# A change to a kernel

A Trainium2 kernel in raw Bass for eight cores. Each change is traced through the code before it is run; then its result is given, and at the end why.

## The inputs

From the reference program:

~~~python
kernel_name = 'mk_prb_d1_jaxref_2048_5bef3d'
def setup_inputs(seed: int = 0):
    np.random.seed(seed)
    _w = jnp.asarray
    def _L0_attn_setup():
        import jax, jax.numpy as jnp
        import numpy as np
        B, S, D = (2, 2048, 2048)
        H, NOPE, ROPE, VD, LORA = (16, 128, 64, 128, 512)
        GS, BASE = (128, 10000.0)
        def _fp4_fakequant(w):
            wt = w.T
            K, N = wt.shape
            g = wt.reshape(K // GS, GS, N)
            amax = jnp.clip(jnp.max(jnp.abs(g), axis=1, keepdims=True), 1e-08, None)
            ws = jnp.clip(g / amax * 6.0, -6.0, 6.0)
            q = jnp.round(ws * 2.0)
            deq = q / 2.0 * (amax / 6.0)
            return deq.reshape(K, N)
        def _apply_rope(x, cos, sin):
            xe, xo = (x[..., ::2], x[..., 1::2])
            re = xe * cos - xo * sin
            ro = xo * cos + xe * sin
            return jnp.stack([re, ro], axis=-1).reshape(x.shape)
        key = jax.random.key(seed)
        ks = jax.random.split(key, 6)
        std = 0.02
        x = jax.random.normal(ks[0], (B, S, D), dtype=jnp.float32)
        wq = _fp4_fakequant(jax.random.normal(ks[1], (H * (NOPE + ROPE), D), dtype=jnp.float32) * std)
        wkv_a = _fp4_fakequant(jax.random.normal(ks[2], (LORA + ROPE, D), dtype=jnp.float32) * std)
        wkv_b = _fp4_fakequant(jax.random.normal(ks[3], (H * (NOPE + VD), LORA), dtype=jnp.float32) * std)
        wo = _fp4_fakequant(jax.random.normal(ks[4], (D, H * VD), dtype=jnp.float32) * std)
        return {'x': x, 'wq': wq, 'wkv_a': wkv_a, 'wkv_b': wkv_b, 'wo': wo}
    _L0_attn_in = _L0_attn_setup()
    def _L0_ffn_setup():
        import jax, jax.numpy as jnp
        import numpy as np
        B, T, D, F, E, K = (2, 1024, 2048, 768, 16, 2)
        key = jax.random.key(seed)
        k0, k1, k2, k3, k4 = jax.random.split(key, 5)
        scale = 0.02
        return {'x': jax.random.normal(k0, (B, T, D), dtype=jnp.float32), 'router_w': jax.random.normal(k1, (D, E), dtype=jnp.float32) * scale, 'gate_w': jax.random.normal(k2, (E, D, F), dtype=jnp.float32) * scale, 'up_w': jax.random.normal(k3, (E, D, F), dtype=jnp.float32) * scale, 'down_w': jax.random.normal(k4, (E, F, D), dtype=jnp.float32) * scale}
    _L0_ffn_in = _L0_ffn_setup()
    _d = {
        "L0_attn_x": _L0_attn_in["x"],
        "L0_attn_wq": _L0_attn_in["wq"],
        "L0_attn_wkv_a": _L0_attn_in["wkv_a"],
        "L0_attn_wkv_b": _L0_attn_in["wkv_b"],
        "L0_attn_wo": _L0_attn_in["wo"],
        "L0_ffn_router_w": _L0_ffn_in["router_w"],
        "L0_ffn_gate_w": _L0_ffn_in["gate_w"],
        "L0_ffn_up_w": _L0_ffn_in["up_w"],
        "L0_ffn_down_w": _L0_ffn_in["down_w"],
    }
    _x0 = _d["L0_attn_x"]
    _d["L0_attn_x"] = jax.random.normal(jax.random.fold_in(jax.random.key(seed), 1), (8, 2048, 2048), dtype=_x0.dtype)
    del _x0
    return _d
~~~

## The kernel

This version passes the check below. Parts that the changes do not touch are left out, as marked.

~~~python
import numpy as np
from contextlib import ExitStack
import concourse.bass as bass
import concourse.mybir as mybir
from concourse.bass_utils import run_bass_kernel_spmd
F32 = mybir.dt.float32
BF16 = mybir.dt.bfloat16
I32 = mybir.dt.int32
AF = mybir.ActivationFunctionType
ALU = mybir.AluOpType
AX = mybir.AxisListType
S = 2048
D = 2048
H = 16
# ... lines 15 to 21 left out
ND = 16
NFC = 6
SCALE = float(1.0 / np.sqrt(NOPE + ROPE))
MAGIC = 12582912.0
TWO_PI = 6.283185307179586
CW1 = 6.28125
# ... lines 28 to 37 stand in the diff
NW = 6
NGU = 3
NDR = 3
# ... lines 41 to 45 left out
def slot_n(s):
    return CBIG if s < NBIG else 128
def row_tiles(s):
    return [(0, 128), (128, 128), (256, CBIG - 256)] if s < NBIG else [(0, 128)]
def slot_row(s):
    return s * CBIG if s < NBIG else SROW0 + (s - NBIG) * 128
TAIL_AT, TAIL_N = 256, CBIG - 256
def slot_tiles(s, dc):
    if s >= NBIG:
        return [0]
    return [0, 128, TAIL_AT] if dc % 2 else [0, 128]
def n_aux(u):
    return {"K": 1, "V": 1, "G": 2, "X": 2}[u[0]] if u[0] != "D" else len(slot_tiles(u[1], u[2]))
STEPS = [(h, g, i) for h in range(H) for g in range(4) for i in range(4)]
def kv_units(st):
# ... lines 61 to 63 left out
    if h + 1 < H and k >= 8 and k % 2 == 0:
        out.append(("K", h + 1, (k - 8) // 2))
    if h % 2 == 1 and h + 1 < H and k < 8:
        out.append(("V", (h + 1) // 2, k))
    return out
def unit_cost(u):
    big = u[1] < NBIG
    if u[0] == "G":
        return 4.5 if big else 2.0
    if u[0] == "X":
# ... lines 74 to 82 left out
    moe = [("X", SEQ[0], tl) for tl in range(len(row_tiles(SEQ[0])))]
# ... lines 84 to 110 left out
AUX = {}
# ... lines 112 to 118 left out
XU = [u for u in ORDER if u[0] == "X"]
# ... lines 120 to 144 left out
def pair_no(G, k):
    h, g = divmod(G, 4)
# ... lines 147 to 159 stand in the diff
def schedule():
    streams = {
        "S": [("S", h, g, i, c) for h, g, i in STEPS for c in range(g + 1)],
        "T": [("T", G, k) for G in range(4 * H) for k in range(pairs(G))],
        "O": [("O", G, k) for G in range(4 * H) for k in range(pairs(G))],
# ... lines 165 to 168 left out
    free = {"PE": 0.0, "ACT": 0.0, "DVE": 0.0}
    order = {"PE": [], "ACT": [], "DVE": []}
    waiting = {"ACT": [], "DVE": []}
    moves = []
    loads = [0.0]
    work = {"S": 0.0, "U": 0.0}
    def pe_work(x):
        if x[0] == "S":
# ... lines 177 to 186 left out
    def weights_at(what, big, span):
        t = max(loads[0], free["PE"] + 1.2) + (span if big else 0.3)
# ... lines 189 to 232 left out
                o = last_aux(("X", u[1], len(row_tiles(u[1])) - 1))
# ... lines 234 to 239 left out
    def then(x):
        if x[0] == "S":
# ... lines 242 to 259 left out
        elif x[0] == "O":
            if x == last_pair(x[1]):
                waiting["ACT"].append((("oS", x[1]), ("oS", x[1]), 0.6, [x]))
        else:
            _, u, b = x
            a, big = AUX[u] + b, u[0] in "KV" or u[1] < NBIG
            if u[0] == "X":
                m = row_tiles(u[1])[u[2]][1] / 128
                waiting["ACT" if b else "DVE"].append((("E", a), ("E", u, b), (1.0 if b else 0.68) * m + 0.02, [x]))
                if b and X_NO[u] + NXR < len(XU):
# ... lines 270 to 276 stand in the diff
                else:
                    waiting["DVE"].append((("E", a), ("E", u, 1), w, [x, ("E", a - 1)]))
                    if G_NO[u] + NGU < len(GU):
                        weights_at(("gu", G_NO[u] + NGU), GU[G_NO[u] + NGU][1] < NBIG, 8.5)
            else:
                waiting["ACT"].append((("E", a), ("E", u, b), 0.6, [x]))
                if u[0] == "D" and b == n_aux(u) - 1:
                    j = D_NO[u]
                    for f in ([j] if u[1] >= NBIG else [] if u[2] % 2 == 0 else [j - 1, j]):
                        if f + NDR < len(DU):
                            weights_at(("dd", f + NDR), DU[f + NDR][1] < NBIG, 6.5)
# ... lines 288 to 291 left out
    while any(at[k] < len(streams[k]) for k in streams) or waiting["ACT"] or waiting["DVE"]:
        best = None
        for e in ("ACT", "DVE"):
            kinds = set()
            for op in waiting[e]:
                r = ready(op[3]) if op[1][0] not in kinds else None
                kinds.add(op[1][0])
                if r is not None:
                    start = max(r, free[e])
# ... lines 301 to 303 left out
        for k in streams:
            if at[k] < len(streams[k]):
                r = ready(needs(streams[k][at[k]]))
                if r is not None:
                    heads[k] = max(r, free["PE"])
        if heads and (best is None or min(heads.values()) < best[0]):
            now = min(heads.values())
            able = [k for k in heads if heads[k] <= now + 0.05]
            scores, units = work["S"] / total["S"], work["U"] / total["U"]
            if "S" in able and scores <= units:
                k = "S"
# ... lines 315 to 318 left out
            elif "U" in able and (units <= scores + 0.004 or "S" not in able):
                k = "U"
            else:
                k = "S"
# ... lines 323 to 326 left out
            free["PE"] = now + pe_work(x)
            end[x] = free["PE"]
            order["PE"].append(x)
# ... lines 330 to 335 stand in the diff
            free[e] = start + op[2]
            end[op[0]] = free[e]
# ... lines 338 to 345 stand in the diff
PE_ORDER, ACT_ORDER, DVE_ORDER, SP_ORDER, SPAN = schedule()
def build_nc():
    nc = bass.Bass("TRN2", target_bir_lowering=False)
    x = nc.dram_tensor("x", [S, D], F32, kind="ExternalInput").ap()
    wq = nc.dram_tensor("wq", [24, 128, 2048], F32, kind="ExternalInput").ap()
# ... lines 351 to 357 left out
    out = nc.dram_tensor("out", [S, D], F32, kind="ExternalOutput").ap()
    xn_d = nc.dram_tensor("xn_d", [S, D], BF16).ap()
    xs_d = nc.dram_tensor("xs_d", [ROWS, D], BF16).ap()
    ys_d = nc.dram_tensor("ys_d", [ROWS, D], BF16).ap()
    qn_d = nc.dram_tensor("qn_d", [H, 128, S], BF16).ap()
    qr_d = nc.dram_tensor("qr_d", [H // 2, 128, S], BF16).ap()
    o_d = nc.dram_tensor("o_d", [4, 128, H * 512], BF16).ap()
    with ExitStack() as Gs:
        EG = Gs.enter_context
        def sem(name):
            return EG(nc.semaphore(name))
        def sems(name, n):
            return [EG(nc.semaphore(f"{name}{k}")) for k in range(n)]
        s_inv, s_id, s_pc, s_tidx, s_zt = sem("inv"), sem("ident"), sem("pconst"), sem("tidx"), sem("zt")
        s_xt, s_xst, s_xr = sems("xt", 3), sems("xst", 4), sems("xr", 2)
        s_zero, s_sc = sem("zero"), sems("sc", 2)
        s_w, s_rwl = sems("w", NW), sem("rwl")
        s_var, s_rstd, s_xn, s_tp, s_xte = sem("var"), sem("rstd"), sem("xn"), sem("tp"), sem("xte")
        s_rt, s_q, s_qe, s_sw, s_rot = sem("rt"), sem("q"), sem("qe"), sem("sw"), sem("rot")
        s_args, s_tab, s_M, s_rk, s_e2, s_pos = (sem("args"), sem("tab"), sem("M"), sem("rk"),
                                                 sem("e2"), sem("pos"))
        s_rows = sem("rows")
        s_dlt, s_qst, s_qrst = sem("dlt"), sems("qst", 2), sem("qrst")
        s_endA, s_endB, s_stored = sem("endA"), sem("endB"), sem("stored")
        s_S, s_max, s_exp, s_dif, s_d, s_norm = (sem("S"), sem("max"), sem("exp"), sem("dif"),
                                                 sem("d"), sem("norm"))
        s_T, s_Te, s_av, s_oe = sem("T"), sem("Te"), sem("av"), sem("oe")
# ... lines 385 to 391 stand in the diff
        s_W, s_fin, s_base, s_tile = sem("W"), sem("fin"), sem("base"), sem("tile")
        cT = EG(nc.sbuf_tensor("cT", [128, 4 * 2048], BF16))
        kr = EG(nc.sbuf_tensor("kr", [128, 2048], BF16))
        guring = [EG(nc.sbuf_tensor(f"guring{k}", [128, 4096], BF16)) for k in range(NGU)]
        xT = [EG(nc.sbuf_tensor(f"xT{k}", [128, ND * CBIG], BF16)) for k in range(2)]
# ... lines 397 to 399 left out
        kT0 = EG(nc.sbuf_tensor("kT0", [128, 2048], BF16))
        qn0 = EG(nc.sbuf_tensor("qn0", [128, 2048], BF16))
        vS0 = EG(nc.sbuf_tensor("vS0", [128, NT * 256], BF16))
        oT0 = [kT0[:, h * 512:(h + 1) * 512] for h in range(4)] + [qn0[:, h * 512:(h + 1) * 512] for h in range(4)] \
# ... lines 404 to 413 left out
        with ExitStack() as As:
            EA = As.enter_context
# ... lines 416 to 422 stand in the diff
            qst = [vS0[:, 0:2048], ddring[2][:, 0:2048]]
            qrst = vS0[:, 2048:4096]
            qA = [EA(nc.sbuf_tensor(f"qA{k}", [128, 512], BF16)) for k in range(2)]
            rt1 = EA(nc.sbuf_tensor("rt1", [128, 512], F32))
            rt2 = EA(nc.sbuf_tensor("rt2", [128, 512], F32))
            inv = EA(nc.sbuf_tensor("inv", [128, 2], F32))
            eps = EA(nc.sbuf_tensor("eps", [128, 1], F32))
            stat = EA(nc.sbuf_tensor("stat", [128, 24], F32))
            mv = [EA(nc.sbuf_tensor(f"mv{k}", [128, 2], F32)) for k in range(3)]
            rs = [EA(nc.sbuf_tensor(f"rs{k}", [128, 1], F32)) for k in range(3)]
            swapM = EA(nc.sbuf_tensor("swapM", [128, 128], BF16))
            strictU = EA(nc.sbuf_tensor("strictU", [128, 128], BF16))
            onesM = EA(nc.sbuf_tensor("onesM", [128, 128], BF16))
# ... lines 436 to 442 stand in the diff
            lg = EA(nc.sbuf_tensor("lg", [128, 256], F32))
            oh1 = EA(nc.sbuf_tensor("oh1", [128, 256], F32))
            oh2 = EA(nc.sbuf_tensor("oh2", [128, 256], F32))
            tA = EA(nc.sbuf_tensor("tA", [128, 256], F32))
            tB = EA(nc.sbuf_tensor("tB", [128, 256], F32))
            tC = EA(nc.sbuf_tensor("tC", [128, 256], F32))
            Mb = EA(nc.sbuf_tensor("Mb", [128, 256], BF16))
            tot = EA(nc.sbuf_tensor("tot", [128, 256], F32))
            inc = EA(nc.sbuf_tensor("inc", [128, 256], F32))
            rank = lg
            v16 = [EA(nc.sbuf_tensor(f"v16_{k}", [128, 16], F32)) for k in range(24)]
            m1, m2, kk, dlt, e2 = v16[0], v16[1], v16[2], v16[3], v16[4]
            psT = [EA(nc.psum_tensor(f"psTA{k}", [128, 1024], BF16)) for k in range(2)]
            psR = EA(nc.psum_tensor("psR", [128, 512], F32))
# ... lines 457 to 465 stand in the diff
                for m in range(5):
                    front.append(("L", nb, m))
# ... lines 468 to 473 left out
            def rot_no(hp, nb):
                return 4 + 4 * hp + nb
            @block.sync
            def _(sy):
# ... lines 478 to 496 left out
                sy.sem_inc(s_endA, 1)
            @block.gpsimd
            def _(g):
# ... lines 500 to 502 left out
                g.affine_select(out=ident[:], in_=ident[:], compare_op=ALU.not_equal, fill=1.0, base=0,
                                pattern=[[-1, 128]], channel_multiplier=1).then_inc(s_id, 1)
# ... lines 505 to 513 left out
                g.affine_select(out=identNeg[:], in_=identNeg[:], compare_op=ALU.not_equal, fill=NEG_BIG,
                                base=0, pattern=[[-1, 128]], channel_multiplier=1)
                g.affine_select(out=upperT[:], in_=upperT[:], compare_op=ALU.is_ge, fill=1.0, base=0,
                                pattern=[[-1, 128]], channel_multiplier=1)
                g.affine_select(out=strictU[:], in_=strictU[:], compare_op=ALU.is_gt, fill=0.0, base=0,
                                pattern=[[1, 128]], channel_multiplier=-1)
                g.drain()
                for half in range(2):
                    lo = half * 64
                    g.affine_select(out=swapM[:, lo:lo + 32], in_=swapM[:, lo:lo + 32],
                                    compare_op=ALU.not_equal, fill=1.0, base=-(lo + 32),
                                    pattern=[[-1, 32]], channel_multiplier=1)
                    g.affine_select(out=swapM[:, lo + 32:lo + 64], in_=swapM[:, lo + 32:lo + 64],
                                    compare_op=ALU.not_equal, fill=1.0, base=-lo,
                                    pattern=[[-1, 32]], channel_multiplier=1)
                g.iota(evi[:], pattern=[[0, 16], [1, 16]], base=0, channel_multiplier=0,
                       allow_small_or_imprecise_dtypes=True)
                g.iota(rev[:], pattern=[[0, 16], [-1, 16]], base=16, channel_multiplier=0,
# ... lines 532 to 538 stand in the diff
                g.memset(seg[:].rearrange("p (e t) -> p e t", t=16)[:, :, 0:1], 0.0)
                g.drain().then_inc(s_pc, 1)
                g.wait_ge(s_xn, 1)
                g.dma_start(rwb[:], rw).then_inc(s_rwl, 16)
                for k in range(5):
                    g.wait_ge(s_xn, 1 + k // 2)
                    g.dma_start(wring[k][:], wkva[k]).then_inc(s_w[k], 16)
                g.wait_ge(s_xn, 9)
                g.dma_start(wring[5][:], wq[0]).then_inc(s_w[5], 16)
                g.dma_start(wkb[0][:], wkvb[0]).then_inc(s_wkb[0], 16)
                g.wait_ge(s_xn, NT)
                g.iota(xt[0][:], pattern=[[1, 2048]], base=0, channel_multiplier=0,
                       allow_small_or_imprecise_dtypes=True).then_inc(s_tidx, 1)
                tile = 0
                for n in range(NW, 29):
                    old = n - NW
                    g.wait_ge(s_q, 15 + old + 1 if old < 5 else q_no(old - 5, 3) + 1)
                    g.dma_start(wring[n % NW][:], wq[n - 5]).then_inc(s_w[n % NW], 16)
                    if n >= 14 and tile < NT:
# ... lines 558 to 560 left out
                        for i in (tile, tile + 1):
                            g.wait_ge(s_xr[i % 2], 16 * (i // 2 + 1))
                            g.indirect_dma_start(
                                out=xs_d, out_offset=bass.IndirectOffsetOnAxis(ap=pos1[:, i:i + 1], axis=0),
                                in_=xnb[i % 2], in_offset=None).then_inc(s_sc[i % 2], 16)
                            g.indirect_dma_start(
                                out=xs_d, out_offset=bass.IndirectOffsetOnAxis(ap=pos2[:, i:i + 1], axis=0),
# ... lines 568 to 580 left out
                g.sem_inc(s_endA, 1)
            @block.tensor
            def _(t):
                t.wait_ge(s_id, 1)
                for f in front:
# ... lines 586 to 607 left out
                    else:
# ... lines 609 to 614 left out
                        for dc in range(ND):
                            ii = t.matmul(psQ[n % 4][:], wring[m][:, dc * 128:(dc + 1) * 128],
                                          xnt(dc, nb * 512, 512), start=(dc == 0), stop=(dc == ND - 1))
                        ii.then_inc(s_q, 1)
                def swap_key(nb):
                    t.wait_ge(s_rot, nb)
                    t.matmul(psW_[:], swapM[:], kr[:, nb * 512:(nb + 1) * 512], start=True,
                             stop=True).then_inc(s_sw, 1)
                def swap_q(k, nb):
                    t.wait_ge(s_qe, q_no(k, nb) + 1)
                    t.wait_ge(s_rot, rot_no(CB[k][1], nb))
                    t.matmul(psW_[:], swapM[:], qA[nb % 2][:], start=True, stop=True).then_inc(s_sw, 1)
                t.wait_ge(s_pc, 1)
                for k, (kind, idx) in enumerate(CB):
                    n = 5 + k
                    t.wait_ge(s_w[n % NW], 16 * (n // NW + 1))
                    for nb in range(4):
                        t.wait_ge(s_qe, q_no(k, nb) - 3)
                        for dc in range(ND):
                            ii = t.matmul(psQ[q_no(k, nb) % 4][:], wring[n % NW][:, dc * 128:(dc + 1) * 128],
# ... lines 635 to 638 left out
                        if kind == "r" and nb >= 1:
                            swap_q(k, nb - 1)
                        if k >= 1 and CB[k - 1][0] == "r" and nb == 0:
                            swap_q(k - 1, 3)
                    if k == 2:
# ... lines 644 to 650 stand in the diff
                def rstd(i):
                    a.wait_ge(s_var, i + 1)
# ... lines 653 to 656 left out
                for f in front:
                    if f[0] == "T":
                        i = f[1]
                        for half in range(2):
# ... lines 661 to 663 left out
                            a.activation(dst, psT[half][:].rearrange("p (dc c) -> p dc c", c=128),
                                         AF.Copy).then_inc(s_xte, 1)
                        if i + 1 < NT:
                            rstd(i + 1)
                    elif f[0] == "L":
# ... lines 669 to 673 left out
                        a.activation(dst, psQ[n % 4][:], AF.Copy).then_inc(s_qe, 1)
# ... lines 675 to 679 left out
                for k, (kind, idx) in enumerate(CB):
                    for nb in range(4):
                        n = q_no(k, nb)
                        a.wait_ge(s_q, n + 1)
                        if kind == "n":
                            if nb == 0 and idx >= 2:
                                a.wait_ge(s_qst[idx % 2], 16 * (idx // 2))
                            a.activation(qst[idx % 2][:, nb * 512:(nb + 1) * 512], psQ[n % 4][:], AF.Copy,
                                         scale=SCALE).then_inc(s_qe, 1)
                        else:
                            a.wait_ge(s_rot, rot_no(idx, nb) - 1)
                            a.activation(qA[nb % 2][:], psQ[n % 4][:], AF.Copy,
                                         scale=SCALE).then_inc(s_qe, 1)
                        if nb == 2 and k >= 1 and CB[k - 1][0] == "r":
                            a.wait_ge(s_rot, rot_no(CB[k - 1][1], 3) + 1)
                            a.dma_start(qr_d[CB[k - 1][1]], qrst).then_inc(s_qrst, 16)
                    if kind == "n":
                        a.wait_ge(s_qe, q_no(k, 3) + 1)
                        a.dma_start(qn_d[idx], qst[idx % 2]).then_inc(s_qst[idx % 2], 16)
# ... lines 699 to 709 stand in the diff
                def stats(i):
                    v.wait_ge(s_xt[i % 3], 16 * (i // 3 + 1))
# ... lines 712 to 724 left out
                def over_t(col):
                    return col[:].unsqueeze(1).to_broadcast([128, 16, 16])
                def over_e(col):
                    return col[:].unsqueeze(2).to_broadcast([128, 16, 16])
# ... lines 729 to 773 left out
                v.tensor_reduce(out=m2[:], in_=te(tC[:]), axis=AX.X, op=ALU.max)
                v.drain()
                v.tensor_tensor(out=dlt[:], in0=m2[:], in1=m1[:], op=ALU.subtract).then_inc(s_dlt, 1)
                v.tensor_tensor(out=te(tA[:]), in0=te(tC[:]), in1=over_e(m2), op=ALU.is_equal)
                v.drain()
                v.tensor_tensor(out=tB[:], in0=tA[:], in1=rev[:], op=ALU.mult)
                v.drain()
                v.tensor_reduce(out=kk[:], in_=te(tB[:]), axis=AX.X, op=ALU.max)
# ... lines 782 to 786 left out
                for nb in range(4):
# ... lines 788 to 792 left out
                    v.tensor_tensor(out=kr[:, ks], in0=rt1[:], in1=rt2[:], op=ALU.add).then_inc(s_rot, 1)
# ... lines 794 to 800 left out
                cnt, Fn, rem, hi, gr0, hi2, lo = v16[5:12]
                SF, SA, SB, bst, idx_, grt, cc = v16[12:19]
                sst, T_, B1, Dl, x1 = v16[19:24]
                v.tensor_copy(cnt[:].unsqueeze(2), inc[:].rearrange("p (e t) -> p e t", t=16)[:, :, 15:16])
# ... lines 805 to 815 stand in the diff
                v.tensor_tensor(out=rem[:], in0=cnt[:], in1=T_[:], op=ALU.subtract)
                v.drain()
# ... lines 818 to 823 left out
                v.tensor_tensor_scan(out=SF[:], data0=one16[:], data1=Fn[:], initial=0.0,
# ... lines 825 to 830 left out
                v.tensor_tensor(out=bst[:], in0=SF[:], in1=Fn[:], op=ALU.subtract)
# ... lines 832 to 841 left out
                v.scalar_tensor_tensor(out=grt[:], in0=idx_[:], scalar=float(NBIG), in1=gr0[:],
# ... lines 843 to 925 left out
                for hp in range(H // 2):
                    for nb in range(4):
                        qs = slice(nb * 512, (nb + 1) * 512)
                        v.wait_ge(s_sw, rot_no(hp, nb) + 1)
                        if nb == 0 and hp >= 1:
                            v.wait_ge(s_qrst, 16 * hp)
# ... lines 932 to 934 left out
                        v.tensor_tensor(out=qrst[:, qs], in0=rt1[:], in1=rt2[:], op=ALU.add).then_inc(s_rot, 1)
                v.drain().then_inc(s_endA, 1)
        with ExitStack() as Bs:
            EB = Bs.enter_context
# ... lines 939 to 941 left out
            qr = [EB(nc.sbuf_tensor(f"qr{k}", [128, 2048], BF16)) for k in range(2)]
            Pg = [EB(nc.sbuf_tensor(f"Pg{k}", [128, 4 * 2048], BF16)) for k in range(2)]
            PT = EB(nc.sbuf_tensor("PT", [128, NT * 512], BF16))
            oS = [EB(nc.sbuf_tensor(f"oS{k}", [128, 512], BF16)) for k in range(2)]
# ... lines 946 to 951 left out
            hT = [EB(nc.sbuf_tensor(f"hT{k}", [128, NFC * CBIG], BF16)) for k in range(2)]
            th = [EB(nc.sbuf_tensor(f"th{k}", [128, CBIG], F32)) for k in range(2)]
            tg = [EB(nc.sbuf_tensor(f"tg{k}", [128, CBIG], F32)) for k in range(2)]
# ... lines 955 to 957 left out
            psO = EB(nc.psum_tensor("psO", [128, 512], F32))
            psX = [EB(nc.psum_tensor(f"psX{k}", [128, 512], F32)) for k in range(NX)]
            psXb = [psX[k][:].bitcast(BF16) for k in range(NX)]
            def xT_half(s, tl, half):
                n, (off, m) = slot_n(s), row_tiles(s)[tl]
                return xT[SEQ_NO[s] % 2][:, half * 8 * n:(half + 1) * 8 * n].rearrange(
                    "p (c r) -> p c r", r=n)[:, :, off:off + m]
# ... lines 965 to 979 stand in the diff
                        out=guring[j % NGU][:], out_offset=None, in_=gu[u[2]],
                        in_offset=bass.IndirectOffsetOnAxis(ap=rowi[:, u[1]:u[1] + 1], axis=0),
                        bounds_check=last_row, oob_is_err=False).then_inc(s_gu[j % NGU], 16)
                def load_dd(j):
                    u = DU[j]
                    g.indirect_dma_start(
                        out=ddring[j % NDR][:], out_offset=None, in_=dd[u[2]],
# ... lines 987 to 992 stand in the diff
                        j = G_NO[u]
                        if u == ("G", SEQ[-1], 0):
                            for v in (("K", H - 1, 3), ("V", H // 2 - 1, 7), XU[-2], XU[-1]):
# ... lines 996 to 1003 left out
                    elif u[0] == "D":
                        j = D_NO[u]
                        o = last_aux(u)
                        frees = [j] if u[1] >= NBIG else [] if u[2] % 2 == 0 else [j - 1, j]
# ... lines 1008 to 1012 left out
                    elif u[0] == "K" and u[1] >= 2 and u[1] % 2 == 0 and u[2] == 3:
                        p = u[1] // 2 + 1
                        if p < H // 2:
# ... lines 1016 to 1029 left out
            def _(sy):
# ... lines 1031 to 1050 left out
                def load_q(h):
# ... lines 1052 to 1055 left out
                    sy.dma_start(qr[h % 2][lo:lo + 64, :], qr_d[h // 2][lo:lo + 64, :]).then_inc(s_qr[h % 2], 16)
                def store_o(G):
                    sy.wait_ge(s_oe, G + 1)
                    sy.dma_start(o_d[G % 4][:, G // 4 * 512:(G // 4 + 1) * 512],
                                 oS[G % 2][:]).then_inc(s_ost[G % 2], 16)
# ... lines 1061 to 1069 stand in the diff
                load_q(1)
                for m in SP_ORDER:
                    if m[0] == "xr":
                        load_rows(m[1])
                    elif m[0] == "y":
                        store_y(m[1], m[2])
# ... lines 1076 to 1088 stand in the diff
            @block.tensor
            def _(t):
                def score(h, g, i, c):
# ... lines 1092 to 1094 left out
                    if g == 0 and i == 0:
                        t.wait_ge(s_qn[h % 2], 16 * (h // 2 + 1))
                        t.wait_ge(s_qr[h % 2], 16 * (h // 2 + 1))
                        if h == 0:
                            t.wait_ge(s_qz, 1)
# ... lines 1100 to 1107 left out
                    ii = t.matmul(ps[:, 0:w], qr[h % 2][:, k * 128:(k + 1) * 128],
# ... lines 1109 to 1112 left out
                def unit(u, b):
# ... lines 1114 to 1126 left out
                    elif kind == "V":
                        _, p, tp = u
# ... lines 1129 to 1154 left out
                            o = AUX[("X", s, len(row_tiles(s)) - 1)]
# ... lines 1156 to 1199 left out
                def values(G, k):
                    h, g = divmod(G, 4)
                    t.wait_ge(s_Te, pair_no(G, k) + 1)
                    if k == 0:
                        t.wait_ge(s_oe, G)
# ... lines 1205 to 1215 left out
                for x in PE_ORDER:
                    if x[0] == "S":
# ... lines 1218 to 1226 left out
            def _(a):
# ... lines 1228 to 1242 left out
                def empty(u, b):
# ... lines 1244 to 1250 left out
                        _, h, nb = u
                        dst, src = kT[h % 2][:, nb * 512:(nb + 1) * 512], psX[o % NX][:]
# ... lines 1253 to 1258 stand in the diff
                        src = psXb[o % NX][:, 0:8 * m].rearrange("p (c r) -> p c r", r=m)
                    a.wait_ge(s_ar[o % NX], aux_count(o))
                    a.activation(dst, src, AF.Copy).then_inc(s_af[o % NX], 1)
                def spread(G):
                    h, g = divmod(G, 4)
                    a.wait_ge(s_dif, 3 * h + g)
                    a.activation(dex[G % 2][:, 0:4 * (g + 1)], dex[G % 2][:, 0:4 * (g + 1)], AF.Exp).then_inc(s_d, 1)
# ... lines 1266 to 1273 stand in the diff
                        exps(x[1], x[2], x[3], x[4])
                    elif x[0] == "dex":
                        spread(x[1])
                    elif x[0] == "oS":
# ... lines 1278 to 1284 left out
            def _(v):
# ... lines 1286 to 1289 left out
                def finalize(G):
                    h, g = divmod(G, 4)
                    v.wait_ge(s_exp, chunks_upto(G))
                    if g == 0:
                        v.reciprocal(fct[G % 2][:, 0:4].unsqueeze(2), tc4(smx[G % 2], 0))
# ... lines 1295 to 1300 left out
                    v.tensor_reduce(out=nm[:], in_=f, axis=AX.X, op=ALU.add)
# ... lines 1302 to 1304 left out
                    v.tensor_tensor(out=f, in0=tc(dex[G % 2], g),
                                    in1=rc[:].unsqueeze(2).to_broadcast([128, 4, g + 1]), op=ALU.mult)
                    v.drain()
                def biggest(h, g, i, c):
                    G, cn = 4 * h + g, chunk_no(h, g, i, c)
                    v.wait_ge(s_S, cn + 1)
                    v.reduce_max(nmx[G % 2][:, i * 4 + c:i * 4 + c + 1], psS[cn % NS][:, 0:width(g, i, c)],
                                 axis=AX.X, negate=True).then_inc(s_max, 1)
# ... lines 1313 to 1321 left out
                def differ(G):
                    g = G % 4
                    v.drain()
                    v.tensor_reduce(out=nm[:], in_=tc4(nmx[G % 2], g), axis=AX.X, op=ALU.min)
                    v.drain()
                    v.tensor_tensor(out=tc(dex[G % 2], g), in0=nm[:].unsqueeze(2).to_broadcast([128, 4, g + 1]),
                                    in1=tc4(nmx[G % 2], g), op=ALU.subtract).then_inc(s_dif, 1)
                def empty(u, b):
                    o = AUX[u] + b
                    if u[0] == "X":
# ... lines 1332 to 1349 left out
                def evac(G, k):
# ... lines 1351 to 1355 left out
                    else:
                        a0, b0 = j * 128, (j + 1) * 128
                        v.tensor_copy(PT[:, 2 * k * 512 + a0:(2 * k + 1) * 512], psP[pr % 2][:, a0:512])
# ... lines 1359 to 1364 stand in the diff
                    elif x[0] == "dif":
                        differ(x[1])
# ... lines 1367 to 1375 left out
        with ExitStack() as Cs:
            EC = Cs.enter_context
            oT1 = EC(nc.sbuf_tensor("oT1", [128, H * 512], BF16))
# ... lines 1379 to 1382 left out
            oTs = [oT0, [oT1[:, h * 512:(h + 1) * 512] for h in range(H)]]
            BLK = [(i, c) for c in range(4) for i in range(4)] + [(i, c) for i in range(4, NT) for c in range(4)]
            @block.gpsimd
            def _(g):
                g.wait_ge(s_endB, 3)
                g.wait_ge(s_stored, 1)
                for i in range(NT):
                    if i >= 4:
                        g.wait_ge(s_base, i - 3)
                    g.indirect_dma_start(
                        out=y1[i % 4][:], out_offset=None, in_=ys_d,
                        in_offset=bass.IndirectOffsetOnAxis(ap=pos1[:, i:i + 1], axis=0)).then_inc(s_y1[i % 4], 16)
                    g.indirect_dma_start(
                        out=y2[i % 4][:], out_offset=None, in_=ys_d,
                        in_offset=bass.IndirectOffsetOnAxis(ap=pos2[:, i:i + 1], axis=0)).then_inc(s_y2[i % 4], 16)
            @block.sync
            def _(sy):
                sy.wait_ge(s_endB, 3)
                sy.dma_start(oT1[:], o_d[1]).then_inc(s_ot[1], 16)
                for i in range(4):
                    sy.dma_start(xp[i][:], x[i * 128:(i + 1) * 128, :]).then_inc(s_xp[i], 16)
                for i in range(NT):
                    if i in (4, 8):
                        n = i // 4 + 1
                        sy.wait_ge(s_W, 4 * i)
                        if n == 2:
                            for dst, b, e in ((kT0[:], 0, 4), (qn0[:], 4, 8), (vS0[:], 8, 16)):
                                sy.dma_start(dst, o_d[2][:, b * 512:e * 512]).then_inc(s_ot[2], 16)
                        else:
                            sy.dma_start(oT1[:], o_d[3]).then_inc(s_ot[3], 16)
# ... lines 1413 to 1427 left out
            def _(t):
                t.wait_ge(s_endB, 3)
                for u, (i, c) in enumerate(BLK):
# ... lines 1431 to 1437 stand in the diff
                        t.wait_ge(s_fin, u - 7)
                    for h in range(H):
                        q0 = (i % 4) * 128
                        ii = t.matmul(psW[u % 8][:], oTs[(i // 4) % 2][h][:, q0:q0 + 128],
                                      wos[4 * c + h // 4][:, h % 4 * 512:(h % 4 + 1) * 512],
                                      start=(h == 0), stop=(h == H - 1))
# ... lines 1444 to 1472 left out
def _host_prep(wq, wkv_a, wkv_b, wo, rw, gw, uw, dw):
# ... lines 1474 to 1477 left out
    nope = [blocks(wq[:, 192 * h:192 * h + 128]) for h in range(H)]
    rope = []
    for hp in range(H // 2):
        cols = []
        for b in (2 * hp * 192, (2 * hp + 1) * 192):
# ... lines 1483 to 1491 stand in the diff
    for p in range(H // 2):
        h0, h1 = 2 * p * 256, (2 * p + 1) * 256
        kk = [blocks(wkv_b[:, b:b + 128]) for b in (h0, h1)]
        vv = blocks(np.concatenate([wkv_b[:, b + 128:b + 256] for b in (h0, h1)], axis=1))
        wkvb_.append(np.concatenate(kk + [vv], axis=1))
    wo_ = wo.reshape(H, 128, 4, 512).transpose(2, 1, 0, 3).reshape(4, 128, 4, 2048).transpose(0, 2, 1, 3)
# ... lines 1498 to 1503 left out
    invc = np.stack([inv_freq[p % 32], np.where(p % 64 < 32, -1.0, 1.0)], axis=1).astype(np.float32)
    m = {"wq": c32(np.stack(wq_)), "wkva": c32(np.stack(wkva_)), "wkvb": c32(np.stack(wkvb_)),
# ... lines 1506 to 1511 left out
def kernel(L0_attn_x, L0_attn_wq, L0_attn_wkv_a, L0_attn_wkv_b, L0_attn_wo,
# ... lines 1513 to 1525 left out
    return np.stack([np.asarray(r["out"]) for r in res.results], axis=0)
~~~

## The check

Each version is built for the chip and then run in the instruction-level simulator with its race detector on. The run must end, and the outputs must be finite and agree with the reference within bounds. A version can fail by a data race, a semaphore race, a deadlock, NaN or inf, wrong values, a read of memory that it has not written, or a refusal by the build. The simulator fills memory that was never written with NaN and refuses most reads of bytes that still belong to an earlier tile.

## Change 1, to the kernel above

~~~diff
--- before.py
+++ after.py
@@ -28,10 +28,11 @@
 CW2 = float(np.float32(TWO_PI - CW1))
 NEG_BIG = -1e30
 LN_EPS = 1e-5
-CBIG = 320
+CBIG = 288
 NBIG = 16
-NSML = 13
+NSML = 14
 NSLOT = NBIG + NSML
+NTHR = 2048 // CBIG
 ROWS = NBIG * CBIG + NSML * 128
 SROW0 = NBIG * CBIG
 SKIP_ROW = 1.0e6
@@ -147,13 +148,15 @@
     return 20 * h + g * (g + 1) + k
 def width(g, i, c):
     return 512 if c < g else (i + 1) * 128
+def o_stores(G):
+    return G // 2 - (1 if G % 2 == 0 and G > 4 * H - 4 else 0)
 def pairs(G):
     return 2 * (G % 4 + 1)
 HAND_OVER = 0.12
 def piece_work(u, b):
     kind = u[0]
     if kind == "G":
-        return 2.26 if u[1] < NBIG else 0.98
+        return 2.05 if u[1] < NBIG else 0.98
     if kind == "D":
         return 1.5 if u[1] < NBIG and slot_tiles(u[1], u[2])[b] == TAIL_AT else 1.32
     return {"K": 0.88, "V": 0.98, "X": 0.52}[kind]
@@ -270,7 +273,7 @@
                     end[("xr", X_NO[u] + NXR)] = free["PE"] + 4.0
                     moves.append((free["PE"], ("xr", X_NO[u] + NXR)))
             elif u[0] == "G":
-                w = 0.49 if big else 0.27
+                w = 0.46 if big else 0.27
                 if b == 0:
                     waiting["ACT"].append((("th", G_NO[u]), ("th", u), w - 0.04, [x]))
                     waiting["DVE"].append((("E", a), ("E", u, 0), w, [("th", G_NO[u])]))
@@ -330,6 +333,8 @@
             then(x)
             if k == "S" and x[2:] == (3, 3, 3) and x[1] + 2 < H:
                 moves.append((free["PE"], ("q", x[1] + 2)))
+            if k == "S" and x[1:] == (H - 2, 3, 3, 3):
+                moves.append((free["PE"], ("oT",)))
         else:
             start, r, e, op = best
             waiting[e].remove(op)
@@ -338,8 +343,6 @@
             order[e].append(op[1])
             if op[1][0] == "oS":
                 moves.append((free[e], ("o", op[1][1])))
-                if op[1][1] == 4 * (H - 1) + 1:
-                    moves.append((free[e], ("oT",)))
             if op[1][0] == "E" and op[1][1][0] == "D":
                 moves.append((free[e], ("y", op[1][1], op[1][2])))
     return order["PE"], order["ACT"], order["DVE"], [m for t, m in sorted(moves, key=lambda x: x[0])], max(free.values())
@@ -385,7 +388,7 @@
         s_ost = sems("ost", 2)
         s_ar, s_af, s_th = sems("ar", NX), sems("af", NX), sem("th")
         s_qn, s_qr, s_wkb, s_xrow = sems("qn", 2), sems("qr", 2), sems("wkb", 2), sems("xrow", NXR)
-        s_qz = sem("qz")
+        s_qz, s_vfree = sem("qz"), sem("vfree")
         s_gu, s_dl, s_yst = sems("gu", NGU), sems("dl", NDR), sems("yst", NYB)
         s_wo, s_ot = sems("wo", 4), sems("ot", 4)
         s_y1, s_y2, s_xp, s_out = sems("y1", 4), sems("y2", 4), sems("xp", 4), sems("out", 4)
@@ -416,7 +419,7 @@
             xnT = EA(nc.sbuf_tensor("xnT", [128, ND * 2048], BF16))
             xt = [guring[k][:].bitcast(F32) for k in range(3)]
             xnb = [xrow[0][:], xrow[1][:], kT0[:], qn0[:]]
-            wring = [xT[0][:, 0:2048], xT[0][:, 2560:4608], xT[1][:, 0:2048], xT[1][:, 2560:4608],
+            wring = [xT[0][:, 0:2048], xT[0][:, 2304:4352], xT[1][:, 0:2048], xT[1][:, 2304:4352],
                      ddring[0][:, 0:2048], ddring[1][:, 0:2048]]
             rwb = EA(nc.sbuf_tensor("rwb", [128, ND * NE], BF16))
             cosT, sinT = kT0, qn0
@@ -436,7 +439,7 @@
             evi = EA(nc.sbuf_tensor("evi", [128, 256], F32))
             rev = EA(nc.sbuf_tensor("rev", [128, 256], F32))
             bidx = EA(nc.sbuf_tensor("bidx", [128, 256], F32))
-            thr = EA(nc.sbuf_tensor("thr", [128, 96], F32))
+            thr = EA(nc.sbuf_tensor("thr", [128, 16 * NTHR], F32))
             pidx = EA(nc.sbuf_tensor("pidx", [128, 1], F32))
             one16 = EA(nc.sbuf_tensor("one16", [128, 16], F32))
             seg = EA(nc.sbuf_tensor("seg", [128, 256], F32))
@@ -457,9 +460,9 @@
             psQ = [EA(nc.psum_tensor(f"psQ{k}", [128, 512], F32)) for k in range(4)]
             psW_ = EA(nc.psum_tensor("psSw", [128, 512], F32))
             CB = [("n", 0), ("n", 1)]
-            for hp in range(6):
+            for hp in range(5):
                 CB += [("n", 2 * hp + 2), ("n", 2 * hp + 3), ("r", hp)]
-            CB += [("n", 14), ("r", 6), ("n", 15), ("r", 7)]
+            CB += [("n", 12), ("r", 5), ("n", 13), ("r", 6), ("n", 14), ("r", 7), ("n", 15)]
             front = [("T", i) for i in range(4)]
             for nb in range(4):
                 front.append(("R", nb))
@@ -532,7 +535,7 @@
                        allow_small_or_imprecise_dtypes=True)
                 g.iota(bidx[:], pattern=[[1, 16], [0, 16]], base=0, channel_multiplier=0,
                        allow_small_or_imprecise_dtypes=True)
-                g.iota(thr[:], pattern=[[0, 16], [CBIG, 6]], base=CBIG, channel_multiplier=0,
+                g.iota(thr[:], pattern=[[0, 16], [CBIG, NTHR]], base=CBIG, channel_multiplier=0,
                        allow_small_or_imprecise_dtypes=True)
                 g.iota(pidx[:], pattern=[[0, 1]], base=0, channel_multiplier=1,
                        allow_small_or_imprecise_dtypes=True)
@@ -644,7 +647,6 @@
                         t.wait_ge(s_M, 1)
                         t.matmul(psR[:, 0:256], strictU[:], Mb[:], start=True, stop=True)
                         t.matmul(psR[:, 256:512], onesM[:], Mb[:], start=True, stop=True).then_inc(s_rk, 1)
-                swap_q(len(CB) - 1, 3)
                 t.drain().then_inc(s_endA, 1)
             @block.scalar
             def _(a):
@@ -699,11 +701,6 @@
                     if k == 0:
                         a.wait_ge(s_dlt, 1)
                         a.activation(e2[:], dlt[:], AF.Exp).then_inc(s_e2, 1)
-                a.wait_ge(s_rot, rot_no(H // 2 - 1, 3) + 1)
-                a.dma_start(qr_d[H // 2 - 1], qrst).then_inc(s_qrst, 16)
-                a.wait_ge(s_qst[0], 16 * 8)
-                a.wait_ge(s_qst[1], 16 * 8)
-                a.wait_ge(s_qrst, 16 * 8)
                 a.drain().then_inc(s_endA, 1)
             @block.vector
             def _(v):
@@ -805,11 +802,11 @@
                 v.drain()
                 v.tensor_tensor(out=te(rank[:]), in0=te(psR[:, 0:256]),
                                 in1=tB[:].rearrange("p (e t) -> p t e", t=16), op=ALU.add)
-                th6 = tA[:, 0:96].rearrange("p (e k) -> p e k", k=6)
-                v.tensor_tensor(out=th6, in0=cnt[:].unsqueeze(2).to_broadcast([128, 16, 6]),
-                                in1=thr[:].rearrange("p (e k) -> p e k", k=6), op=ALU.is_ge)
-                v.drain()
-                v.tensor_reduce(out=Fn[:], in_=th6, axis=AX.X, op=ALU.add)
+                thn = tA[:, 0:16 * NTHR].rearrange("p (e k) -> p e k", k=NTHR)
+                v.tensor_tensor(out=thn, in0=cnt[:].unsqueeze(2).to_broadcast([128, 16, NTHR]),
+                                in1=thr[:].rearrange("p (e k) -> p e k", k=NTHR), op=ALU.is_ge)
+                v.drain()
+                v.tensor_reduce(out=Fn[:], in_=thn, axis=AX.X, op=ALU.add)
                 v.drain()
                 v.tensor_scalar(out=T_[:], in0=Fn[:], scalar1=float(CBIG), scalar2=None, op0=ALU.mult)
                 v.drain()
@@ -965,15 +962,12 @@
             NG = 4 * H
             wos = [wkb[0][:], wkb[1][:], xrow[0][:], xrow[1][:]] \
                 + [guring[k][:, c:c + 2048] for k in range(3) for c in (0, 2048)] \
-                + [xT[k][:, c:c + 2048] for k in range(2) for c in (0, 2560)] \
+                + [xT[k][:, c:c + 2048] for k in range(2) for c in (0, 2304)] \
                 + [ddring[k][:, 0:2048] for k in range(2)]
             @block.gpsimd
             def _(g):
                 last_row = g.to_reg(NE * 128 - 1)
                 g.wait_ge(s_endA, 5)
-                g.memset(qr[0][64:128, :], 0.0)
-                g.memset(qr[1][0:64, :], 0.0)
-                g.drain().then_inc(s_qz, 1)
                 def load_gu(j):
                     u = GU[j]
                     g.indirect_dma_start(
@@ -987,6 +981,8 @@
                         in_offset=bass.IndirectOffsetOnAxis(ap=rowi[:, u[1]:u[1] + 1], axis=0),
                         bounds_check=last_row, oob_is_err=False).then_inc(s_dl[j % NDR], 16)
                 for j in range(NDR):
+                    if j == 2:
+                        g.wait_ge(s_vfree, 1)
                     load_dd(j)
                 for u in ORDER:
                     if u[0] == "G":
@@ -1061,9 +1057,14 @@
                 def first_outputs():
                     sy.wait_ge(s_S, chunks_upto(4 * H - 5))
                     sy.wait_ge(s_ost[0], 16 * (2 * (H - 2) + 1))
+                    sy.wait_ge(s_oe, 4 * (H - 2))
                     for dst, b, e in ((kT0[:, 0:2048], 0, 4), (qn0[:, 0:2048], 4, 8), (vS0[:, 0:7 * 512], 8, 15)):
                         sy.dma_start(dst, o_d[0][:, b * 512:e * 512]).then_inc(s_ot[0], 16)
                 sy.wait_ge(s_endA, 5)
+                sy.wait_ge(s_qst[0], 16 * 8)
+                sy.wait_ge(s_qst[1], 16 * 8)
+                sy.wait_ge(s_qrst, 16 * 8)
+                sy.sem_inc(s_vfree, 1)
                 load_q(0)
                 for x in range(NXR):
                     load_rows(x)
@@ -1076,13 +1077,12 @@
                     elif m[0] == "q":
                         load_q(m[1])
                     elif m[0] == "o":
-                        store_o(m[1])
+                        if m[1] != NG - 4:
+                            store_o(m[1])
                     else:
                         first_outputs()
-                sy.wait_ge(s_ost[0], 16 * (NG // 2 - 1))
-                sy.dma_start(oT0[H - 1], o_d[0][:, (H - 1) * 512:]).then_inc(s_ot[0], 16)
                 for k in range(2):
-                    sy.wait_ge(s_ost[k], 16 * (NG // 2))
+                    sy.wait_ge(s_ost[k], 16 * o_stores(NG + k))
                 for k in range(NYB):
                     sy.wait_ge(s_yst[k], y_stores(k, N_Y))
                 sy.sem_inc(s_stored, 1)
@@ -1253,6 +1253,8 @@
                     elif kind == "V":
                         _, p, tp = u
                         dst, src = vS[p % 2][:, tp * 512:(tp + 1) * 512], psX[o % NX][:]
+                        if (p, tp) == (0, 0):
+                            a.wait_ge(s_vfree, 1)
                     else:
                         m = row_tiles(u[1])[u[2]][1]
                         dst = xT_half(u[1], u[2], 1)
@@ -1266,8 +1268,8 @@
                 def outputs(G):
                     a.wait_ge(s_av, pair_no(G + 1, 0) if G + 1 < NG else 20 * H)
                     if G >= 2:
-                        a.wait_ge(s_ost[G % 2], 16 * (G // 2))
-                    a.activation(oS[G % 2][:], psO[:], AF.Copy).then_inc(s_oe, 1)
+                        a.wait_ge(s_ost[G % 2], 16 * o_stores(G))
+                    a.activation(oT0[H - 1] if G == NG - 4 else oS[G % 2][:], psO[:], AF.Copy).then_inc(s_oe, 1)
                 a.wait_ge(s_endA, 5)
                 for x in ACT_ORDER:
                     if x[0] == "exp":
@@ -1359,6 +1361,9 @@
                         v.tensor_copy(PT[:, (2 * k + 1) * 512 + b0:(2 * k + 2) * 512],
                                       psP[pr % 2][:, 512 + b0:1024]).then_inc(s_Te, 1)
                 v.wait_ge(s_endA, 5)
+                v.memset(qr[0][64:128, :], 0.0)
+                v.memset(qr[1][0:64, :], 0.0)
+                v.drain().then_inc(s_qz, 1)
                 for x in DVE_ORDER:
                     if x[0] == "max":
                         biggest(x[1], x[2], x[3], x[4])
@@ -1431,7 +1436,7 @@
                     if i < 4 and i % 4 == 0:
                         t.wait_ge(s_wo[c], 64)
                     if u == 0:
-                        t.wait_ge(s_ot[0], 64)
+                        t.wait_ge(s_ot[0], 48)
                     elif i >= 4 and i % 4 == 0 and c == 0:
                         t.wait_ge(s_ot[i // 4], 48 if i == 8 else 16)
                     if u >= 8:
@@ -1483,9 +1488,9 @@
             cols += [b + 128 + 2 * i for i in range(32)] + [b + 128 + 2 * i + 1 for i in range(32)]
         rope.append(blocks(wq[:, cols]))
     wq_ = nope[0:2]
-    for hp in range(6):
+    for hp in range(5):
         wq_ += [nope[2 * hp + 2], nope[2 * hp + 3], rope[hp]]
-    wq_ += [nope[14], rope[6], nope[15], rope[7]]
+    wq_ += [nope[12], rope[5], nope[13], rope[6], nope[14], rope[7], nope[15]]
     pe = [LORA + 2 * i for i in range(32)] + [LORA + 2 * i + 1 for i in range(32)]
     wkva_ = [blocks(wkv_a[:, m * 128:(m + 1) * 128]) for m in range(4)] + [blocks(wkv_a[:, pe + pe])]
     wkvb_ = []
~~~

### Trace

1. The diff in order.
   - CBIG 320→288, NSML 13→14, new NTHR = 7.
   - New `o_stores`; two scheduler costs changed.
   - The ("oT",) move goes from after oS 61 to after score (14,3,3,3).
   - New semaphore s_vfree.
   - `wring` and `wos` offsets 2560→2304.
   - `thr` becomes 16·NTHR wide.
   - CB and `wq_` are reordered; the final `swap_q` and ACT's closing store and waits go.
   - The threshold count uses 7 columns.
   - The qr memsets move from Pool to DVE.
   - ddring[2], V(0,0) and SP get the s_vfree handshake.
   - `first_outputs` gains an s_oe wait.
   - Output 60 goes straight to oT0[15]; counts on s_ost and s_ot[0] follow.

2. Sizes. `xT` has ND·CBIG = 16·288 = 4608 columns. The slice 2304:4352 stays inside and equals the start of half 1 (8·288 = 2304). `wring` entries 0:2048 and 2304:4352 are disjoint. Tails become (256, 32). An X tail fills `psXb[:, 0:8*m]` = 256 columns, within a bank. ROWS = 4608 + 1792 = 6400 = 50·128. The buffers sized by CBIG shrink and `thr` grows by 64 bytes, so no space sum is needed. The tail matmuls, the zero fill and the row stores are left out. They are unchanged, and the printed code names the tail through TAIL_AT and CBIG, so nothing printed shows a stale 64.

3. Threshold count. `thr` is base 288, step 288, 7 entries: 288 … 2016. An expert can hold at most 2048 tokens, and floor(2048/288) = 7, so `is_ge` summed gives Fn exactly. The view `tA[:, 0:112]` fits in 256 columns, and writer and reader use the same k=7 split with a drain between. Are 16 big and 14 small slots enough? The assignment arithmetic is partly left out. With 4096 picks over 16 experts the mean is 256, so an expert usually fits one 288-row slot and a spill needs a small one. No printed line shows an overflow.

4. CB order. New list: n0, n1; for hp 0..4 n, n, r (k = 2..16); then n12 (17), r5 (18), n13 (19), r6 (20), n14 (21), r7 (22), n15 (23). That is 24 entries. The host builds nope[0:2], five triples, nope[12], rope[5], nope[13], rope[6], nope[14], rope[7], nope[15]: the same sequence. Does dropping `swap_q(len(CB) - 1, 3)` lose a swap? The last r is k=22; its block 3 is swapped at k=23, nb=0 by `CB[k - 1][0] == "r"`. All 32 query swaps remain. Its store is issued by ACT at k=23, nb=2 after s_rot ≥ rot_no(7,3)+1, so the removed explicit store is not missed. For n13, qst[1] waits 16·6 = 96, and the odd stores 1,3,…,11 number six. For hp=7 DVE waits s_qrst ≥ 112; the seventh store comes at k=21, nb=2. The counts close.

5. The waits removed from ACT. The stores still in flight at endA read vS0[:, 0:4096] (qst[0], qrst) and ddring[2]. None reads a tensor of the As stack, so reuse of that space is safe. Who writes those bytes next? V units go to ACT (`waiting["ACT"]` in the else branch), and V(0,0) waits s_vfree; ACT issues in order, so the later V(0,tp) follow, provided V(0,0) leads the left-out listing. ddring[2] is first loaded at `j == 2` behind the same wait. SP raises s_vfree after s_qst[0], s_qst[1] and s_qrst reach 128, eight stores each. `load_q(0)` follows those waits on SP, so its DRAM reads are ordered too. The Trainium skill (DMA page) says the full increment means that the data has landed. SP waits on nothing from phase B before the increment, so there is no cycle.

6. The qr memsets on DVE. VectorE may write bf16 in SBUF at partitions 64–127 and 0–63. They run after endA 5; the drain increments s_qz, which PE awaits at h=0. `load_q` writes the other 64 partitions of each buffer (`lo:lo + 64`), so the two writers are disjoint. DVE is in order and waits on nothing new. Closed.

7. `o_stores`. G=60: 30, stores 0,2,…,58 number 30. G=62: 31−1 = 30, still right because 60 is skipped. G=61: 30; G=63: 31. End: o_stores(64) = 32−1 = 31 even stores, o_stores(65) = 32 odd ones. Each matches `if m[1] != NG - 4`. `store_o(62)` waits s_oe ≥ 63, and outputs(60) still increments s_oe. No hang.

8. Output 60 into oT0[15]. G=60 is h=15, g=0. With kT0 and qn0 holding heads 0–7, oT0[15] is vS0[:, 3584:4096]. vS0 last held p=6, for heads 12 and 13 (G ≤ 55); heads 14 and 15 use vS[1]. ACT waits s_av ≥ pair_no(61,0), which covers every value matmul through G=60, so no reader remains. `first_outputs` writes vS0[0:3584] only, so it does not overlap. Phase C reads oT0[15] after s_endB ≥ 3. The engines raising s_endB are left out; ACT, PE and DVE are the natural three, as SP adds s_stored separately.

9. `first_outputs` moved earlier. It overwrites kT0 and qn0, last read by head 14's scores: s_S ≥ chunks_upto(59). It overwrites vS0: s_oe ≥ 56 covers head 13's values through PE→s_av→ACT→s_oe. It reads o_d[0] heads 0..14: s_ost[0] ≥ 16·29, and even G 0..56 number 29. Three DMAs give s_ot[0] = 48, and the PE wait changed to 48.

10. Could SP block at ("oT",) before issuing store 56? The move carries the end time of score (14,3,3,3). G=59 has 16 chunks, while Pg alternates by G%2, so its exps must follow the transposes of G=57; those refill PT slots that the value matmuls of G=56 read. Thus O(56) precedes the late scores of G=59, and oS 56 (0.6) becomes ready in ACT's list well before. The ready tests are partly left out, but the dependence of psS on exps puts ("o",56) earlier in the sorted moves. Does the s_S wait on SP starve PE? Moves with earlier times come before it; PE work up to that score needs only those.

11. Weighing. The riskiest new access is the early overwrite of kT0, qn0 and vS0, closed by s_S, s_ost[0] and s_oe; next is the move order on SP, closed by the Pg and PT reuse. No certain fault stands on the printed lines. The remaining doubt sits in left-out tail code with 32 rows and slot assignment. The forecast is a pass.

Verdict before the run: it passes the check (chance of passing: 79 in 100).

### Result

The version passed the check. It also gave the right result on a Trainium2 chip.

## Why change 1 passed

A near version deadlocked:

~~~text
DeadlockException: Deadlock detected!
simulate(): machine quiescent with 5 timeline(s) still parked — deadlock:
  Core 0: ACT waits for DVE, DVE waits for ACT.
  Core 0: ACT is stuck at I-3473 (EventSemaphore, just before kernel.py:693): rot (Sem133) is 28 and must be >= 29. DVE I-4024 (TensorTensor, kernel.py:932) would add 1, but comes 4 instructions after I-4020, where DVE is stuck; 7 more instructions would add to it.
  Core 0: DVE is stuck at I-4020 (EventSemaphore, just before kernel.py:929): qrst (Sem144) is 80 and must be >= 96. ACT I-3476 (DMACopy, kernel.py:697) would add 16, but comes 3 instructions after I-3473, where ACT is stuck; 2 more instructions would add to it.
[cut]
~~~

From that version to this one:

~~~diff
--- before.py
+++ after.py
@@ -461,7 +461,7 @@
             psW_ = EA(nc.psum_tensor("psSw", [128, 512], F32))
             CB = [("n", 0), ("n", 1)]
-            for hp in range(6):
+            for hp in range(5):
                 CB += [("n", 2 * hp + 2), ("n", 2 * hp + 3), ("r", hp)]
-            CB += [("r", 6), ("n", 14), ("r", 7), ("n", 15)]
+            CB += [("n", 12), ("r", 5), ("n", 13), ("r", 6), ("n", 14), ("r", 7), ("n", 15)]
             front = [("T", i) for i in range(4)]
             for nb in range(4):
@@ -1489,7 +1489,7 @@
         rope.append(blocks(wq[:, cols]))
     wq_ = nope[0:2]
-    for hp in range(6):
+    for hp in range(5):
         wq_ += [nope[2 * hp + 2], nope[2 * hp + 3], rope[hp]]
-    wq_ += [rope[6], nope[14], rope[7], nope[15]]
+    wq_ += [nope[12], rope[5], nope[13], rope[6], nope[14], rope[7], nope[15]]
     pe = [LORA + 2 * i for i in range(32)] + [LORA + 2 * i + 1 for i in range(32)]
     wkva_ = [blocks(wkv_a[:, m * 128:(m + 1) * 128]) for m in range(4)] + [blocks(wkv_a[:, pe + pe])]
~~~

The order of `CB` is where the near version broke. ACT stores `qrst` for pair hp only in the following block, after its nb=2 activation: `if nb == 2 and k >= 1 and CB[k - 1][0] == "r":`. DVE writes the next pair into `qrst` only after `v.wait_ge(s_qrst, 16 * hp)`.

The near version had ("r", 5) directly before ("r", 6). In block r6 at nb=2, ACT first ran `a.wait_ge(s_rot, rot_no(idx, nb) - 1)`: rot_no(6, 2) = 4 + 24 + 2 = 30, so it needed 29. That is the rotation (6, 0), which DVE held until qrst reached 96. The sixth store, which brings qrst from 80 to 96, stood after ACT's wait. The message shows this pair: rot 28 of 29, qrst 80 of 96.

Here n13 stands between r5 and r6. Its `kind == "n"` arm has no s_rot wait before the nb=2 activation, so the only s_rot wait in that block before the store is for rotation (5, 3), s_rot ≥ 28, which does not depend on that store. Each r block is followed by an n block; n15 also carries the last swap and the r7 store, so the closing swap and store could go; the closing waits on `s_qst` and `s_qrst` moved to SP.

The deciding rule, from the code and message: a store deferred into the next block must not stand behind a wait that needs that store.

The trace in hindsight. The forecast was right. Step 4 decided it: it recounted the 24 blocks, the host order, and placed the r6 store at k=21, nb=2, with qrst 112 for hp=7. Step 4 counted stores and named the s_rot wait of the r7 store, but did not test what ACT awaits before the other stores, so the cycle that two neighbouring r blocks form was never examined.

Steps 2 and 3 left the tail matmuls and slot assignment to left-out lines. Step 8 took the V buffers' turn-over, and step 10 the order of store 56 before ("oT",), partly from left-out lines. The pass settles these doubts for the checked input; other token distributions are not run.

To carry over. When a block list is reordered and a block's store is issued inside the next block, check for each neighbouring pair which waits precede that store, and whether any needs the store itself.
